# A change to a kernel

A Trainium2 kernel in Tile. Each change is traced through the code before it is run; then its result is given, and at the end why.

## The inputs

From the reference program:

~~~python
kernel_name = 'mk_xattn_ffn_d1_seqx_r4_a1f975'
~~~

The reference program's inputs, by name, type and shape:

~~~text
x: float32 [4, 512, 512]
ctx_1024: float32 [4, 512, 256]
L0_xattn_Wq: float32 [512, 512]
L0_xattn_bq: float32 [512]
L0_xattn_Wk: float32 [256, 512]
L0_xattn_bk: float32 [512]
L0_xattn_Wv: float32 [256, 512]
L0_xattn_bv: float32 [512]
L0_xattn_Wkv_dca: float32 [256, 1024]
L0_xattn_bkv_dca: float32 [1024]
L0_xattn_qn_w: float32 [32]
L0_xattn_qn_b: float32 [32]
L0_xattn_kn_w: float32 [32]
L0_xattn_kn_b: float32 [32]
L0_xattn_kn_dca_w: float32 [32]
L0_xattn_kn_dca_b: float32 [32]
L0_xattn_Wo: float32 [512, 512]
L0_xattn_bo: float32 [512]
L0_ffn_gate_w: float32 [64, 512]
L0_ffn_w_gate: float32 [64, 352, 512]
L0_ffn_w_up: float32 [64, 352, 512]
L0_ffn_w_down: float32 [64, 512, 352]
L0_ffn_sh_gate: float32 [704, 512]
L0_ffn_sh_up: float32 [704, 512]
L0_ffn_sh_down: float32 [512, 704]
~~~

## The kernel

This version passes the check below. Parts that the changes do not touch are left out, as marked.

~~~python
from contextlib import ExitStack
import concourse.bass as bass
import concourse.tile as tile
from concourse import mybir
from concourse.masks import make_identity, make_upper_triangular
from concourse._compat import with_exitstack
F32 = mybir.dt.float32
I32 = mybir.dt.int32
U32 = mybir.dt.uint32
AF = mybir.ActivationFunctionType
ALU = mybir.AluOpType
AX = mybir.AxisListType
P = 128
B, S, D = 4, 512, 512
SC, KD = 512, 256
DCA = 16
SM = SC - DCA
H, HD = 16, 32
NT = B * S // P
TB = S // P
NC = D // P
E, F, TOPK = 64, 352, 6
CAP = 2 * ((B * S * TOPK + E - 1) // E)
CT = CAP // P
NCOL = E * CT
NSLOT = E * CAP
FS = 704
FC = [(0, 128), (128, 128), (256, 96)]
FSC = [(i * P, min(P, FS - i * P)) for i in range((FS + P - 1) // P)]
SCALE = HD ** -0.5
LN_EPS, QK_EPS = 1e-5, 1e-6
WIDTHS = (160, 192, 224, 256, CAP)
HALF = P // 2
BEFORE = 2
FAR = float(1 << 20)
@with_exitstack
def xattn_moe_kernel(ctx, tc, a, out):
    nc = tc.nc
    const = ctx.enter_context(tc.tile_pool(name="const", bufs=1))
    keep = ctx.enter_context(tc.tile_pool(name="keep", bufs=1))
    dram = ctx.enter_context(tc.tile_pool(name="dram", bufs=1, space=bass.MemoryType.DRAM))
    h2_d = dram.tile([B * S, D], F32, name="h2_d")
    list_d = [dram.tile([NSLOT, 1], I32, name=f"list_d{k}") for k in range(TOPK)]
    eo_d = dram.tile([NSLOT, D], F32, name="eo_d")
    acc = keep.tile([P, NT, D], F32, name="acc")
    nc.sync.dma_start(acc[:, 0, :], a["x"][0:P, :])
    ident = const.tile([P, P], F32, name="ident")
    make_identity(nc, ident)
    before = const.tile([P, P], F32, name="before")
    make_upper_triangular(nc, before, val=1.0, diag=False)
    ones = const.tile([P, P], F32, name="ones")
    nc.gpsimd.memset(ones, 1.0)
    mhalf = const.tile([P, H], F32, name="mhalf")
    nc.gpsimd.memset(mhalf, -0.5)
    expert_id = const.tile([P, E], F32, name="expert_id")
    nc.gpsimd.iota(expert_id, pattern=[[1, E]], base=0, channel_multiplier=0,
                   allow_small_or_imprecise_dtypes=True)
    token_id = const.tile([P, NT], I32, name="token_id")
    nc.gpsimd.iota(token_id, pattern=[[P, NT]], base=0, channel_multiplier=1)
    zero_i = const.tile([P, NCOL], I32, name="zero_i")
    nc.gpsimd.memset(zero_i, 0)
    for k in range(TOPK):
        nc.gpsimd.dma_start(list_d[k].rearrange("(p c) o -> p (c o)", p=P), zero_i)
    slot_get = keep.tile([P, NT, TOPK], I32, name="slot_get")
    top_w = keep.tile([P, NT, TOPK], F32, name="top_w")
    taken = keep.tile([P, E], F32, name="taken")
    nc.gpsimd.memset(taken, 0.0)
    def layernorm_of(pool, src, tag):
        st = pool.tile([P, 6], F32, tag=tag + "_st", name=tag + "_st")
        nc.vector.bn_stats(st, src)
        mv = pool.tile([P, 2], F32, tag=tag + "_mv", name=tag + "_mv")
        nc.vector.bn_aggr(mv, st)
        ve = pool.tile([P, 1], F32, tag=tag + "_ve", name=tag + "_ve")
        nc.vector.tensor_scalar(ve, mv[:, 1:2], LN_EPS, None, ALU.add)
        r = pool.tile([P, 1], F32, tag=tag + "_r", name=tag + "_r")
        nc.gpsimd.tensor_tensor(r, ve, mhalf[:, :1], ALU.pow)
        return mv[:, 0:1], r
    slabs = ctx.enter_context(tc.tile_pool(name="slabs", bufs=8))
    def slab(*shape):
        n = 1
        for m in shape:
            n *= m
        names = "abc"[:len(shape)]
        return slabs.tile([P, NC * D], F32, tag="slab", name="slab")[:, :n].rearrange(
            f"p ({' '.join(names)}) -> p {' '.join(names)}", **dict(zip(names, shape)))
    sh_gu, sh_down = [], []
    def load_shared():
        for c in range(NC):
            sh_gu.append(slab(2 * FS))
            nc.sync.dma_start(sh_gu[-1], a["sh_guT"][c * P:(c + 1) * P, :])
        for f in range(0, len(FSC), 3):
            sh_down.append(slab(3, D))
            full = min(3, FS // P - f)
            nc.sync.dma_start(sh_down[-1][:, :full, :],
                              a["sh_downT"][f * P:(f + full) * P, :].rearrange("(c p) n -> p c n", p=P))
            if full < 3:
                nc.sync.dma_start(sh_down[-1][:FS % P, full, :], a["sh_downT"][(f + full) * P:, :])
    def swiglu(get, fc, f0, fn, hid, xT):
        def product(dst, w0):
            for c in range(NC):
                nc.tensor.matmul(dst, sh_gu[c][:, w0:w0 + P], xT[:, c, :], start=c == 0, stop=c == NC - 1)
        pg, pu = get.pair()
        product(pg, f0)
        if fn == P:
            product(pu, FS + FS % P + f0)
        else:
            pu = pg[fn:]
        sg = get.sg()
        nc.scalar.activation(sg[:fn], pg[:fn], AF.Silu)
        nc.vector.tensor_tensor(hid[fc // 3][:fn, fc % 3, :], sg[:fn], pu[:fn], ALU.mult)
    def shared(b, get):
        hin = get.hin()
        nc.sync.dma_start(hin, h2_d[b * S:(b + 1) * S, :].rearrange("(m p) n -> p m n", p=P))
        yield
        xT = slab(NC, S)
        for d in range(NC):
            tp = get.tp()
            for m in range(TB):
                nc.tensor.transpose(tp[:, m * P:(m + 1) * P], hin[:, m, d * P:(d + 1) * P], ident)
            nc.vector.tensor_copy(xT[:, d, :], tp)
        hid = [get.hid() for _ in range(0, len(FSC), 3)]
        for fc, (f0, fn) in enumerate(FSC):
            yield
            swiglu(get, fc, f0, fn, hid, xT)
        for m in range(TB):
            yield
            pd = get.pd()
            for fc, (f0, fn) in enumerate(FSC):
                nc.tensor.matmul(pd, hid[fc // 3][:fn, fc % 3, m * P:(m + 1) * P], sh_down[fc // 3][:fn, fc % 3, :],
                                 start=fc == 0, stop=fc == len(FSC) - 1)
            t = b * TB + m
            nc.vector.tensor_tensor(acc[:, t, :], pd, acc[:, t, :], ALU.add)
    with ExitStack() as att:
        wts = att.enter_context(tc.tile_pool(name="wts", bufs=1))
        w2 = att.enter_context(tc.tile_pool(name="w2", bufs=2))
        small = att.enter_context(tc.tile_pool(name="small", bufs=4))
        ps_s = att.enter_context(tc.tile_pool(name="ps_s", bufs=2, space=bass.MemoryType.PSUM))
        ps_x = att.enter_context(tc.tile_pool(name="ps_x", bufs=2, space=bass.MemoryType.PSUM))
        ps_m = att.enter_context(tc.tile_pool(name="ps_m", bufs=1, space=bass.MemoryType.PSUM))
        ps_c = att.enter_context(tc.tile_pool(name="ps_c", bufs=1, space=bass.MemoryType.PSUM))
        wq = slab(NC, D)
        wkv, wkvd = slab(2, KD // P, D), slab(2, KD // P, D)
        wk, wv, wkd, wvd = wkv[:, 0], wkv[:, 1], wkvd[:, 0], wkvd[:, 1]
        kv_rows = slab(4, 1, D)
        wo = wts.tile([P, NC, D], F32, name="wo")
        gate = wts.tile([P, NC, E], F32, name="gate")
        rows = {n: wts.tile([P, 1, D], F32, name=n) for n in ("bq", "bo")}
        rows.update((n, kv_rows[:, i]) for i, n in enumerate(("bk", "bv", "bkd", "bvd")))
        lnp = wts.tile([P, 6], F32, name="lnp")
        yd = wts.tile([B * DCA, KD], F32, name="yd")
        ys = {}
        def load_y(b):
            for i in range(SC // P):
                ys[b, i] = w2.tile([P, KD], F32, tag="y", name="y", bufs=5)
                nc.sync.dma_start(ys[b, i], a["ctx"][b * SC + i * P:b * SC + (i + 1) * P, :])
        def load_w(eng, dst, n):
            eng.dma_start(dst, a[n].rearrange("(c p) n -> p c n", p=P))
        def load_row(eng, n):
            eng.dma_start(rows[n][:, 0, :], a[n].partition_broadcast(P))
# ... lines 160 to 178 left out
        def centred(w, n):
            v = w.rearrange("p c (h d) -> p (c h) d", d=HD)
            m = small.tile([P, NC * H], F32, tag="ce", name="ce")[:, :n * H]
            nc.vector.tensor_reduce(m, v, AX.X, ALU.add)
            nc.vector.tensor_scalar(m, m, -1.0 / HD, None, ALU.mult)
            nc.vector.tensor_tensor(v, v, m.unsqueeze(2).to_broadcast([P, n * H, HD]), ALU.add)
# ... lines 185 to 188 left out
        def bank():
            return ps_x.tile([P, 512], F32, tag="x", name="x")
        def wide_bank():
            return ps_m.tile([P, 512], F32, tag="mm", name="mm")
        def transposes(src, n, m=P):
            tp = bank().rearrange("p (c n) -> p c n", n=P)
            for c in range(n):
                nc.tensor.transpose(tp[:, c, :m], src[:, c * P:(c + 1) * P], ident[:m, :m])
            return tp[:, :n, :m]
        def head_norm(dst, ps, bias, j, rest, m=P):
            cen = w2.tile([P, D], F32, tag="hn_cen", name="hn_cen")
            nc.vector.tensor_tensor(cen[:m], ps[:m], bias[:m, 0, :], ALU.add)
            sq = w2.tile([P, D], F32, tag="hn_sq", name="hn_sq")
# ... lines 202 to 204 left out
            var = small.tile([P, H], F32, tag="hn_var", name="hn_var")
            nc.vector.tensor_reduce(var[:m], sq[:m].rearrange("p (h d) -> p h d", h=H), AX.X, ALU.add)
            nc.vector.tensor_scalar(var[:m], var[:m], 1.0 / HD, QK_EPS, ALU.mult, ALU.add)
            r = small.tile([P, H], F32, tag="hn_r", name="hn_r")
# ... lines 209 to 215 left out
            nc.scalar.activation(dst, tp, AF.Identity, bias=lnp[:, j + 1:j + 2], scale=lnp[:, j:j + 1])
        def project(ps, lT, w, m=P, part=None):
            n = w.shape[1]
            for c in range(n) if part is None else range(part * n // 2, (part + 1) * n // 2):
                nc.tensor.matmul(ps[:m], lT[:, c, :], w[:, c, :], start=c == 0, stop=c == n - 1)
        vd = wts.tile([B * DCA, D], F32, name="vd")
        kTd = wts.tile([P, B, NC, NC * DCA], F32, name="kTd")
        nc.gpsimd.memset(kTd, 0.0)
        def tails():
# ... lines 225 to 227 left out
            ydT = w2.tile([P, KD // P, m], F32, tag="ydT", name="ydT", bufs=1)
# ... lines 229 to 237 left out
            kd = w2.tile([P, NC, m], F32, tag="kd", name="kd", bufs=1)
# ... lines 239 to 243 left out
        def context_tile(b, i, kT, kv):
            y = ys.pop((b, i))
            yT = w2.tile([P, KD // P, P], F32, tag="yT", name="yT")
# ... lines 247 to 260 left out
        def query_tile(t, qT, made_tail):
            xn = w2.tile([P, D], F32, tag="xn", name="xn", bufs=1)
# ... lines 263 to 267 left out
            xnT = w2.tile([P, NC, P], F32, tag="xnT", name="xnT", bufs=1)
# ... lines 269 to 285 left out
            nd = small.tile([P, H], F32, tag="nd", name="nd")
# ... lines 287 to 293 left out
        def scores(g, qT, kT):
            pss = []
            for r in range(NC):
                if r % 2 == 0:
                    pss.append(ps_s.tile([P, 2, SC], F32, tag="ps", name="ps"))
                nc.tensor.matmul(pss[-1][:, r % 2, :SM], qT[r * HD:(r + 1) * HD, g, :],
                                 kT[r * HD:(r + 1) * HD, g, :SM], start=True, stop=True)
            nm = small.tile([P, NC], F32, tag="nm", name="nm")
            return pss, nm
        def maximum(pss, nm, i):
            nc.vector.tensor_reduce(nm[:, 2 * i:2 * i + 2], pss[i][:, :, :SM], AX.X, ALU.max, negate=True)
        def exponentials(pr, pss, nm, sm, g, i):
            for r in (2 * i, 2 * i + 1):
                nc.scalar.activation(pr[:, r, :SM], pss[i][:, r % 2, :SM], AF.Exp, bias=nm[:, r:r + 1],
                                     accum_out=sm[:, g * NC + r:g * NC + r + 1])
        def mix_tail(pr, g, pd, rd, sm):
            hs = slice(g * NC, (g + 1) * NC)
            f = small.tile([P, NC], F32, tag="f", name="f")
            nc.vector.tensor_tensor(f, sm[:, hs], rd[:, hs], ALU.mult)
            nc.vector.tensor_tensor(pr[:, :, SM:], pd[:, hs, :], f.unsqueeze(2).to_broadcast([P, NC, DCA]),
                                    ALU.mult)
        def turned(pr, c):
            tp = bank().rearrange("p (h n) -> p h n", n=P)
            for r in range(NC):
                nc.tensor.transpose(tp[:, r, :], pr[:, r, c * P:(c + 1) * P], ident)
            return tp
        def copied(tp, engine):
            pT = w2.tile([P, NC, P], F32, tag="pT", name="pT", bufs=5)
            (engine.copy if engine is nc.scalar else engine.tensor_copy)(pT, tp)
            return pT
        def values(pc, g, c, pT, kv):
            for r in range(NC):
                h = g * NC + r
                nc.tensor.matmul(pc[r * HD:(r + 1) * HD, g, :], kv[:, c, h * HD:(h + 1) * HD], pT[:, r, :],
                                 start=c == 0, stop=c == SC // P - 1)
        def inverse_sums(sm):
            rs = small.tile([P, H], F32, tag="rs", name="rs")
            nc.vector.reciprocal(rs, sm)
            wide = w2.tile([P, H, HD], F32, tag="wide", name="wide", bufs=1)
            nc.gpsimd.tensor_copy(wide, rs.unsqueeze(2).to_broadcast([P, H, HD]))
            return wide
        def finish(t, pc, wide):
            pb = transposes(wide.rearrange("p h d -> p (h d)"), NC)
            rb = w2.tile([P, NC, P], F32, tag="rb", name="rb", bufs=1)
            nc.scalar.copy(rb, pb)
            cT = w2.tile([P, NC, P], F32, tag="cT", name="cT", bufs=1)
            nc.vector.tensor_tensor(cT, pc, rb, ALU.mult)
            yield
            po = wide_bank()
            project(po, cT, wo, part=0)
            yield
            project(po, cT, wo, part=1)
            nc.vector.tensor_tensor(acc[:, t, :], po, acc[:, t, :], ALU.add)
            mean, r = layernorm_of(small, acc[:, t, :], "ln2")
            h2 = w2.tile([P, D], F32, tag="h2", name="h2")
            nc.gpsimd.tensor_scalar(h2, acc[:, t, :], mean, r, ALU.subtract, ALU.mult)
            nc.sync.dma_start(h2_d[t * P:(t + 1) * P, :], h2)
            yield
            yield
            yield
            hT = w2.tile([P, NC, P], F32, tag="hT", name="hT", bufs=1)
            nc.scalar.copy(hT, transposes(h2, NC))
            yield
            yield
            pl = bank()
            project(pl[:, :E], hT, gate)
            nm = small.tile([P, 1], F32, tag="r_nm", name="r_nm")
            nc.vector.tensor_reduce(nm, pl[:, :E], AX.X, ALU.max, negate=True)
            ex = small.tile([P, E], F32, tag="r_ex", name="r_ex")
            se = small.tile([P, 1], F32, tag="r_se", name="r_se")
# ... lines 364 to 366 left out
            top = small.tile([P, 8], F32, tag="r_top", name="r_top")
            nc.vector.max(top, ex)
            ti = small.tile([P, 8], U32, tag="r_ti", name="r_ti")
            nc.vector.max_index(ti, top, ex)
            tf = small.tile([P, 8], F32, tag="r_tf", name="r_tf")
            nc.vector.tensor_copy(tf, ti)
            hot = w2.tile([P, TOPK, E], F32, tag="r_hot", name="r_hot")
            nc.vector.tensor_tensor(hot, expert_id.unsqueeze(1).to_broadcast([P, TOPK, E]),
                                    tf[:, :TOPK].unsqueeze(2).to_broadcast([P, TOPK, E]), ALU.is_equal)
            goes = small.tile([P, E], F32, tag="r_goes", name="r_goes")
            nc.vector.tensor_reduce(goes, hot.rearrange("p k e -> p e k"), AX.X, ALU.add)
            yield
            yield
            re = small.tile([P, 1], F32, tag="r_re", name="r_re")
            nc.vector.reciprocal(re, se)
            nc.vector.tensor_scalar(top[:, :TOPK], top[:, :TOPK], re, None, ALU.mult)
            ws = small.tile([P, 1], F32, tag="r_ws", name="r_ws")
            nc.vector.tensor_reduce(ws, top[:, :TOPK], AX.X, ALU.add)
            nc.vector.tensor_scalar(ws, ws, 1e-20, None, ALU.add)
            rw = small.tile([P, 1], F32, tag="r_rw", name="r_rw")
# ... lines 387 to 390 left out
            nc.vector.tensor_tensor(hot, hot, pp[:, :E].unsqueeze(1).to_broadcast([P, TOPK, E]), ALU.mult)
            nc.gpsimd.tensor_tensor(taken, taken, goes, ALU.add)
            yield
            place = small.tile([P, TOPK], F32, tag="r_place", name="r_place")
            nc.vector.tensor_reduce(place, hot, AX.X, ALU.add)
            slot = small.tile([P, TOPK], F32, tag="r_slot", name="r_slot")
            nc.vector.scalar_tensor_tensor(slot, tf[:, :TOPK], float(CAP), place, ALU.mult, ALU.add)
            far = small.tile([P, TOPK], F32, tag="r_far", name="r_far")
            nc.vector.tensor_scalar(far, place, float(CAP), FAR, ALU.is_ge, ALU.mult)
            nc.vector.tensor_tensor(slot, slot, far, ALU.add)
            put = small.tile([P, TOPK], I32, tag="r_put", name="r_put")
            nc.vector.tensor_copy(put, slot)
            nc.vector.tensor_scalar(slot_get[:, t, :], slot, float(NSLOT - 1), None, ALU.min)
            has = small.tile([P, TOPK], F32, tag="r_has", name="r_has")
            nc.vector.tensor_scalar(has, slot, float(NSLOT), rw, ALU.is_lt, ALU.mult)
            nc.vector.tensor_tensor(top_w[:, t, :], top[:, :TOPK], has, ALU.mult)
            for k in range(TOPK):
                if k % 2 == 0:
                    yield
                nc.gpsimd.indirect_dma_start(
                    out=list_d[k][:, :],
                    out_offset=bass.IndirectOffsetOnAxis(ap=put[:, k:k + 1], axis=0),
                    in_=token_id[:, t:t + 1], in_offset=None,
                    bounds_check=NSLOT - 1, oob_is_err=False)
        def new_context():
            return slab(NC, SC), slab(SC // P, D)
        def new_query():
            return w2.tile([P, NC, P], F32, tag="qT", name="qT")
        def run(gens):
            left = []
            for g in gens:
                try:
                    next(g)
                    left.append(g)
                except StopIteration:
                    pass
            return left
        def new_tail():
            return (w2.tile([P, H, DCA], F32, tag="pd", name="pd"),
                    small.tile([P, H], F32, tag="rd", name="rd"), small.tile([P, H], F32, tag="sm", name="sm"))
        kvs, qTs, tail = {0: new_context()}, {}, {}
        def query(t):
            qTs[t] = new_query()
            tail[t] = new_tail()
            return query_tile(t, qTs[t], tail[t])
        def context(b, i):
            if i == 0:
                kvs[b] = new_context()
            return context_tile(b, i, *kvs[b])
# ... lines 440 to 454 left out
        step = [0]
        side = []
        def beside():
            side.extend((n, make()) for n, make in begin.pop(step[0], ()))
            last = owner[step[0] % per_tile]
            for part in sorted(side, key=lambda p: p[0] == last):
                if next(part[1], side) is side:
                    side.remove(part)
            step[0] += 1
        def load_batch(b):
            for tn in range(b * TB, (b + 1) * TB):
                nc.sync.dma_start(acc[:, tn, :], a["x"][tn * P:(tn + 1) * P, :])
            load_y(b)
        load_batch(1)
        engines = {mybir.EngineType.PE, mybir.EngineType.Activation, mybir.EngineType.DVE, mybir.EngineType.Pool}
        with tc.manual_schedule(engines=engines):
            new = scores(0, qTs[0], kvs[0][0])
            pr = w2.tile([P, NC, SC], F32, tag="pr", name="pr")
# ... lines 473 to 475 left out
            for u, (t, g) in enumerate(units):
                b, i = divmod(t, TB)
                pd, rd, sm = tail[t]
                if g == 0:
                    pc = ps_c.tile([P, NC, P], F32, tag="pc", name="pc")
# ... lines 481 to 488 left out
                if u + 1 < len(units):
                    tn, gn = units[u + 1]
                    new = scores(gn, qTs[tn], kvs[tn // TB][0])
                    pr = w2.tile([P, NC, SC], F32, tag="pr", name="pr")
                pT = [copied(turned(pr_u, c), nc.scalar) for c in range(2)]
                if u + 1 < len(units):
                    maximum(*new, 0)
                    maximum(*new, 1)
                    exponentials(pr, *new, tail[tn][2], gn, 0)
                beside()
                pT.append(copied(turned(pr_u, 2), nc.scalar))
                pT.append(copied(turned(pr_u, 3), nc.vector))
                if u + 1 < len(units):
                    exponentials(pr, *new, tail[tn][2], gn, 1)
                for c in range(2):
                    values(pc, g, c, pT[c], kvs[b][1])
                if g < NC - 1:
                    beside()
                for c in range(2, SC // P):
                    values(pc, g, c, pT[c], kvs[b][1])
                if g == NC - 1:
                    side.append(("finish", finish(t, pc, wide)))
                    beside()
            class Here:
                hin = hid0 = staticmethod(lambda: w2.tile([P, NC, SC], F32, tag="pr", name="pr"))
                hid = staticmethod(lambda: Here.hid0()[:, :3, :])
                sg = staticmethod(lambda: w2.tile([P, NC, P], F32, tag="pT", name="pT", bufs=5).rearrange(
                    "p a b -> p (a b)"))
                pair = staticmethod(lambda: (lambda ps: (ps[:, 0, :], ps[:, 1, :]))(
                    ps_s.tile([P, 2, SC], F32, tag="ps", name="ps")))
                pd = staticmethod(lambda: ps_s.tile([P, 2, SC], F32, tag="ps", name="ps")[:, 0, :])
                tp = staticmethod(bank)
            work = shared(0, Here)
            next(work)
            for steps, fill in ((2, 2), (10, 1), (2, 1), (3, 1)):
                for _ in range(steps):
                    beside()
                for _ in range(fill):
                    next(work)
            while side:
                beside()
            for _ in work:
                pass
    swp = ctx.enter_context(tc.tile_pool(name="swp", bufs=1))
    ewp = ctx.enter_context(tc.tile_pool(name="ewp", bufs=2))
    m2 = ctx.enter_context(tc.tile_pool(name="m2", bufs=2))
    cgp = ctx.enter_context(tc.tile_pool(name="cgp", bufs=6))
    psum = ctx.enter_context(tc.tile_pool(name="psum", bufs=1, space=bass.MemoryType.PSUM))
    banks = {n: [psum.tile([P, 512], F32, name=f"{n}{i}") for i in range(2)] for n in ("pg", "pu", "tx", "pd")}
    turn = dict.fromkeys(banks, 0)
    def bank(name):
        turn[name] ^= 1
        return banks[name][turn[name]]
    class There:
        hin = staticmethod(lambda: slab(TB, D))
        hid = staticmethod(lambda: m2.tile([P, CT, D], F32, tag="eo", name="eo"))
        sg = staticmethod(lambda: m2.tile([P, 512], F32, tag="sg", name="sg"))
        pair = staticmethod(lambda: (bank("pg"), bank("pu")))
        pd = staticmethod(lambda: bank("pd"))
        tp = staticmethod(lambda: bank("tx"))
    def up_weights(e):
        wgu = ewp.tile([P, NC, 2 * F], F32, tag="wgu", name="wgu")
        nc.sync.dma_start(wgu, a["w_gu"][e])
        return wgu
    def down_weights(e):
        wd = ewp.tile([P, len(FC), D], F32, tag="wd", name="wd")
        nf = F // P
        nc.sync.dma_start(wd[:, :nf, :], a["w_down"][e, :nf * P, :].rearrange("(c p) n -> p c n", p=P))
        nc.sync.dma_start(wd[:F - nf * P, nf, :], a["w_down"][e, nf * P:, :])
        return wd
    lists = swp.tile([P, NCOL], I32, name="lists")
    kind_i = swp.tile([P, E], I32, name="kind_i")
    def plan():
        tl = bank("tx")
        for r0 in range(0, NCOL, P):
            rn = min(P, NCOL - r0)
            li = m2.tile([P, TOPK, P], I32, tag="li", name="li", bufs=1)
            for k in range(TOPK):
                nc.scalar.dma_start(li[:rn, k, :], list_d[k].rearrange("(r p) o -> r (p o)", p=P)[r0:r0 + rn, :])
            lf = m2.tile([P, P], F32, tag="lf", name="lf")
            nc.vector.tensor_reduce(lf[:rn, :], li[:rn].rearrange("p k n -> p n k"), AX.X, ALU.add)
            nc.tensor.transpose(tl[:, r0:r0 + rn], lf[:rn, :], ident[:rn, :rn])
        nc.vector.tensor_copy(lists, tl[:, :NCOL])
        total = bank("tx")
        nc.tensor.matmul(total[:, :E], ones, taken, start=True, stop=True)
        over = swp.tile([P, len(WIDTHS) - 1, E], F32, name="over")
        for i, w in enumerate(WIDTHS[:-1]):
            nc.vector.tensor_scalar(over[:, i, :], total[:, :E], float(w), None, ALU.is_gt)
        kind_f = swp.tile([P, E], F32, name="kind_f")
        nc.vector.tensor_reduce(kind_f, over.rearrange("p w e -> p e w"), AX.X, ALU.add)
        nc.vector.tensor_copy(kind_i, kind_f)
    def tokens(e):
        xg = []
        for c in range(CT):
            x = m2.tile([P, D], F32, tag=f"xg{c}", name=f"xg{c}")
            nc.gpsimd.indirect_dma_start(
                out=x[:, :], out_offset=None, in_=h2_d[:, :],
                in_offset=bass.IndirectOffsetOnAxis(ap=lists[:, e * CT + c:e * CT + c + 1], axis=0))
            xg.append(x)
        return xg
    PE = mybir.EngineType.PE
    def where_over(n, kind, work, else_work):
        k = sum(w <= n for w in WIDTHS)
        if k == 0:
            work()
        else:
            with tc.If(kind >= k) as cmp:
                work()
            with cmp.Else():
                else_work()
    def by_width(kind, work, lo=0, hi=len(WIDTHS)):
        if hi - lo == 1:
            work(WIDTHS[lo])
            return
        mid = (lo + hi) // 2
        with tc.If(kind < mid) as cmp:
            by_width(kind, work, lo, mid)
        with cmp.Else():
            by_width(kind, work, mid, hi)
    def turned_tokens(xg, kind):
        xT = m2.tile([P, NC, CAP], F32, tag="xT", name="xT")
# ... lines 610 to 614 left out
            def turn():
                for d in range(NC):
                    nc.tensor.transpose(tp[:, d, :], xg[c][:, d * P:(d + 1) * P], ident)
# ... lines 618 to 621 left out
    UP = F + n2 - HALF
    def gate_up_product(dst, w0, wgu, xT, n):
        for c in range(NC):
            nc.tensor.matmul(dst[:, :n], wgu[:, c, w0:w0 + P], xT[:, c, :n], start=c == 0, stop=c == NC - 1)
    def gate_up(hid, fc, wgu, xT, kind):
        f0, _ = FC[fc]
        pg, pu = bank("pg"), bank("pu")
        def both(n):
            gate_up_product(pg, f0, wgu, xT, n)
            gate_up_product(pu, UP + f0, wgu, xT, n)
        by_width(kind, both)
        sg = m2.tile([P, 512], F32, tag="sg", name="sg")
        nc.scalar.activation(sg[:, :CAP], pg[:, :CAP], AF.Silu)
        nc.vector.tensor_tensor(hid[:, fc, :CAP], sg[:, :CAP], pu[:, :CAP], ALU.mult)
    def gate_up_last(hid, wgu, xT, kind):
        ph, pg = bank("pu"), bank("pg")
        def both(n):
            gate_up_product(pg, f2, wgu, xT, n)
            for c in range(NC // 2):
                for i in range(2):
                    nc.tensor.matmul(ph[i * HALF:(i + 1) * HALF, :n], wgu[:, i * NC // 2 + c, UP + f2:UP + f2 + HALF],
                                     xT[:, i * NC // 2 + c, :n], start=c == 0, stop=c == NC // 2 - 1)
        by_width(kind, both)
        sg = m2.tile([P, 512], F32, tag="sg", name="sg")
        nc.scalar.activation(sg[:n2, :CAP], pg[:n2, :CAP], AF.Silu)
        nc.vector.tensor_tensor(hid[HALF:n2, 2, :CAP], sg[HALF:n2, :CAP], pg[n2:, :CAP], ALU.mult)
        uh = m2.tile([HALF, CAP], F32, tag="uh", name="uh", bufs=1)
# ... lines 649 to 651 left out
    def down(e, hid, wd, kind):
        eo = m2.tile([P, CT, D], F32, tag="eo", name="eo")
        rows = eo_d[e * CAP:(e + 1) * CAP, :]
        def part(pd, m, fc):
            fn = FC[fc][1]
            nc.tensor.matmul(pd, hid[:fn, fc, m * P:(m + 1) * P], wd[:fn, fc, :],
                             start=fc == 0, stop=fc == len(FC) - 1)
        def half(pd, i):
            for fc, (f0, fn) in enumerate(FC):
                for d in range(2):
                    nc.tensor.matmul(pd[d * HALF:(d + 1) * HALF, i * D // 2:(i + 1) * D // 2],
                                     hid[:fn, fc, P + i * HALF:P + (i + 1) * HALF],
                                     wd[:fn, fc, d * D // 2:(d + 1) * D // 2],
                                     start=fc == 0, stop=fc == len(FC) - 1)
        def little(dst, rows):
            nc.tensor.matmul(dst[:, :32], rows, wd[:, 0, :32], start=True, stop=True)
        pd0, pd1 = banks["pd"]
        part(pd0, 0, 0)
        yield
        part(pd0, 0, 1)
        where_over(2 * P, kind, lambda: [part(pd1, 2, fc) for fc in range(len(FC))],
                   lambda: little(pd1, hid[:, 0, 2 * P:]))
        nc.scalar.copy(eo[:, 2, :], pd1)
        yield
        half(pd1, 0)
        where_over(P + HALF, kind, lambda: half(pd1, 1), lambda: little(pd1[:HALF, D // 2:], hid[:, 0, P:P + HALF]))
        nc.scalar.copy(eo[:, 1, :], pd1)
        for d in range(2):
            nc.sync.dma_start(rows[P:2 * P, d * D // 2:(d + 1) * D // 2].rearrange("(i p) n -> p i n", p=HALF),
                              eo[d * HALF:(d + 1) * HALF, 1, :].rearrange("p (i n) -> p i n", i=2))
        part(pd0, 0, 2)
        nc.scalar.copy(eo[:, 0, :], pd0)
        nc.sync.dma_start(rows.rearrange("(m p) n -> p m n", p=P)[:, ::2, :], eo[:, ::2, :])
        yield
    before_experts = [shared(b, There) for b in range(1, BEFORE)]
    for work in before_experts:
        next(work)
    plan()
    held = up_weights(0)
    wd = down_weights(0)
    for work in before_experts:
        for _ in work:
            pass
    kinds = [nc.values_load(kind_i[0:1, e:e + 1], engines=[PE], min_val=0, max_val=len(WIDTHS) - 1,
                            skip_runtime_bounds_check_because="a sum of len(WIDTHS) - 1 comparisons")
             for e in range(E)]
    xg = {e: tokens(e) for e in range(2)}
    turned = turned_tokens(xg.pop(0), kinds[0])
    xT = next(turned)
    for _ in turned:
        pass
    rest = iter(())
    with tc.manual_schedule(engines={PE}):
        for e in range(E):
            wgu, xT_e = held, xT
            if e + 1 < E:
                held = up_weights(e + 1)
            if e + 2 < E:
                xg[e + 2] = tokens(e + 2)
            hid = m2.tile([P, len(FC), CAP], F32, tag="ehid", name="ehid")
            turned = turned_tokens(xg.pop(e + 1), kinds[e + 1]) if e + 1 < E else iter(())
            gate_up(hid, 0, wgu, xT_e, kinds[e])
            xT = next(turned, None)
            next(turned, None)
            next(rest, None)
            next(turned, None)
            gate_up(hid, 1, wgu, xT_e, kinds[e])
            next(rest, None)
            gate_up_last(hid, wgu, xT_e, kinds[e])
            next(rest, None)
            rest = down(e, hid, wd, kinds[e])
            if e + 1 < E:
                wd = down_weights(e + 1)
        for _ in rest:
            pass
    left = {t: TOPK + (t >= BEFORE * TB) for t in range(NT)}
    def added(t):
        left[t] -= 1
        if not left[t]:
            nc.sync.dma_start(out[t * P:(t + 1) * P, :], acc[:, t, :])
    places = [(cgp, "g")] * 6 + [(m2, f"xg{c}") for c in range(CT)] * 2
    ahead = len(places) - 2
    gathered = []
    def gather(t, k):
        pool, tag = places[len(gathered) % len(places)]
        g = pool.tile([P, D], F32, tag=tag, name=tag)
        nc.gpsimd.indirect_dma_start(
            out=g[:, :], out_offset=None, in_=eo_d[:, :],
            in_offset=bass.IndirectOffsetOnAxis(ap=slot_get[:, t, k:k + 1], axis=0))
        gathered.append((t, k, g))
    def combine(rows):
        ready = iter(rows)
        for i in range(len(rows)):
            while len(gathered) < min(i + ahead, len(rows)):
                gather(*next(ready))
            t, k, g = gathered[i]
            nc.vector.scalar_tensor_tensor(acc[:, t, :], g, top_w[:, t, k:k + 1], acc[:, t, :],
                                           ALU.mult, ALU.add)
            added(t)
            yield
    late = range(BEFORE, B)
    whole = [t for b in range(BEFORE) for t in range(b * TB, (b + 1) * TB)]
    tiles = []
    for i, b in enumerate(late):
        tiles += whole[i * len(whole) // len(late):(i + 1) * len(whole) // len(late)] + list(
            range(b * TB, (b + 1) * TB))
    sums = combine([(t, k) for t in tiles for k in range(TOPK)])
    steps = len(late) * (len(FSC) + TB)
    done = 0
    for b in late:
        for n, _ in enumerate(shared(b, There)):
            if n < 2:
                continue
            if n > len(FSC) + 1:
                added(b * TB + n - len(FSC) - 2)
            done += 1
            for _ in range(NT * TOPK * done // (steps - 4) - NT * TOPK * (done - 1) // (steps - 4)):
                next(sums, None)
        added(b * TB + TB - 1)
    for _ in sums:
        pass
def kernel(**inputs):
    import numpy as np
    import concourse.bacc as bacc
    from concourse.bass_utils import run_bass_kernel_spmd
    i = {n: np.asarray(v) for n, v in inputs.items()}
    x_, f_ = "L0_xattn_", "L0_ffn_"
    def k_v(w):
        w = w.reshape(w.shape[:-1] + (H, 2, HD))
        return [w[..., j, :].reshape(w.shape[:-3] + (D,)) for j in range(2)]
    def experts(w):
        return w.reshape(E, F, NC, P).transpose(0, 3, 2, 1)
    host = {
        "x": i["x"].reshape(B * S, D),
        "ctx": i["ctx_1024"].reshape(B * SC, KD),
        "wq": i[x_ + "Wq"], "bq": i[x_ + "bq"],
        "wo": i[x_ + "Wo"], "bo": i[x_ + "bo"],
        "gate_wT": i[f_ + "gate_w"].T,
        "w_down": i[f_ + "w_down"].transpose(0, 2, 1),
        "sh_gateT": i[f_ + "sh_gate"].T, "sh_upT": i[f_ + "sh_up"].T, "sh_downT": i[f_ + "sh_down"].T,
    }
    gate, up = experts(i[f_ + "w_gate"]), experts(i[f_ + "w_up"])
    f = FC[-1][0]
    host["w_gu"] = np.concatenate([gate, up[..., f + HALF:], up[..., :f + HALF]], axis=3)
    host["sh_guT"] = np.concatenate([host.pop("sh_gateT"), np.roll(host.pop("sh_upT"), FS % P, axis=1)], axis=1)
    host["wk"], host["wv"] = k_v(np.concatenate([i[x_ + "Wk"], i[x_ + "Wv"]], axis=1))
    host["bk"], host["bv"] = k_v(np.concatenate([i[x_ + "bk"], i[x_ + "bv"]]))
    host["wkd"], host["wvd"] = np.split(i[x_ + "Wkv_dca"], 2, axis=1)
    host["bkd"], host["bvd"] = np.split(i[x_ + "bkv_dca"], 2)
    host["lnp"] = np.stack([np.tile(i[x_ + n], P // HD) for n in
                            ("qn_w", "qn_b", "kn_w", "kn_b", "kn_dca_w", "kn_dca_b")], axis=1)
    nc = bacc.Bacc("TRN2", target_bir_lowering=False, num_devices=1)
    arrays, aps = {}, {}
    for n, v in host.items():
        v = np.ascontiguousarray(v)
        arrays[f"in_{n}"] = v
        aps[n] = nc.dram_tensor(f"in_{n}", v.shape, mybir.dt.from_np(v.dtype), kind="ExternalInput").ap()
    out = nc.dram_tensor("out", (B * S, D), F32, kind="ExternalOutput").ap()
    with tile.TileContext(nc) as tc:
        xattn_moe_kernel(tc, aps, out)
    r = run_bass_kernel_spmd(nc, [arrays], core_ids=[0])
    return r.results[0]["out"].reshape(B, S, D)
~~~

## The check

Each version is built for the chip and then run in the instruction-level simulator with its race detector on. The run must end, and the outputs must be finite and agree with the reference within bounds. A version can fail by a data race, a semaphore race, a deadlock, NaN or inf, wrong values, a read of memory that it has not written, or a refusal by the build. The simulator fills memory that was never written with NaN and refuses most reads of bytes that still belong to an earlier tile. Tile gives a tile its slot at its first write; tiles of one tag take their slots in the order in which the code first writes them, while other ready work may be reordered; a deadlock over slots is found when the kernel is built. The race detector takes semaphore waits and drains, with what follows from them, as order. Queue order serves between TensorE's matmuls and transposes, except in the row-tile case below; on another engine it does not order a compute instruction's write after an earlier compute instruction's read, whatever the distance. It also counts as data races, when nothing orders them, two engines on one PSUM bank and 32-partition quadrant, reads included; two matmuls from different row tiles of one tiling mode into one bank and quadrant; and two Pool instructions in which different Q7 cores both read or both write the same 16 partitions, the cores being counted from each operand's start partition. A wait on an engine's compute instruction covers its earlier compute instructions. Most reads of SBUF or PSUM bytes last written under another tensor's name are refused, padding included.

## Change 1, to the kernel above

~~~diff
--- before.py
+++ after.py
@@ -40,6 +40,7 @@
     keep = ctx.enter_context(tc.tile_pool(name="keep", bufs=1))
     dram = ctx.enter_context(tc.tile_pool(name="dram", bufs=1, space=bass.MemoryType.DRAM))
     h2_d = dram.tile([B * S, D], F32, name="h2_d")
+    h2T_d = dram.tile([D, B * S], F32, name="h2T_d")
     list_d = [dram.tile([NSLOT, 1], I32, name=f"list_d{k}") for k in range(TOPK)]
     eo_d = dram.tile([NSLOT, D], F32, name="eo_d")
     acc = keep.tile([P, NT, D], F32, name="acc")
@@ -95,41 +96,37 @@
                               a["sh_downT"][f * P:(f + full) * P, :].rearrange("(c p) n -> p c n", p=P))
             if full < 3:
                 nc.sync.dma_start(sh_down[-1][:FS % P, full, :], a["sh_downT"][(f + full) * P:, :])
-    def swiglu(get, fc, f0, fn, hid, xT):
+    def shared(b, get):
+        xT = slab(NC, S)
+        nc.sync.dma_start(xT, h2T_d.rearrange("(c p) n -> p c n", p=P)[:, :, b * S:(b + 1) * S])
+        yield
+        hid = [get.hid() for _ in range(0, len(FSC), 3)]
         def product(dst, w0):
             for c in range(NC):
                 nc.tensor.matmul(dst, sh_gu[c][:, w0:w0 + P], xT[:, c, :], start=c == 0, stop=c == NC - 1)
-        pg, pu = get.pair()
-        product(pg, f0)
-        if fn == P:
-            product(pu, FS + FS % P + f0)
-        else:
-            pu = pg[fn:]
-        sg = get.sg()
-        nc.scalar.activation(sg[:fn], pg[:fn], AF.Silu)
-        nc.vector.tensor_tensor(hid[fc // 3][:fn, fc % 3, :], sg[:fn], pu[:fn], ALU.mult)
-    def shared(b, get):
-        hin = get.hin()
-        nc.sync.dma_start(hin, h2_d[b * S:(b + 1) * S, :].rearrange("(m p) n -> p m n", p=P))
-        yield
-        xT = slab(NC, S)
-        for d in range(NC):
-            tp = get.tp()
-            for m in range(TB):
-                nc.tensor.transpose(tp[:, m * P:(m + 1) * P], hin[:, m, d * P:(d + 1) * P], ident)
-            nc.vector.tensor_copy(xT[:, d, :], tp)
-        hid = [get.hid() for _ in range(0, len(FSC), 3)]
         for fc, (f0, fn) in enumerate(FSC):
-            yield
-            swiglu(get, fc, f0, fn, hid, xT)
+            pg, pu = get.pair()
+            product(pg, f0)
+            if fn == P:
+                product(pu, FS + FS % P + f0)
+            else:
+                pu = pg[fn:]
+            yield
+            sg = get.sg()
+            nc.scalar.activation(sg[:fn], pg[:fn], AF.Silu)
+            nc.vector.tensor_tensor(hid[fc // 3][:fn, fc % 3, :], sg[:fn], pu[:fn], ALU.mult)
+            yield
         for m in range(TB):
-            yield
             pd = get.pd()
             for fc, (f0, fn) in enumerate(FSC):
                 nc.tensor.matmul(pd, hid[fc // 3][:fn, fc % 3, m * P:(m + 1) * P], sh_down[fc // 3][:fn, fc % 3, :],
                                  start=fc == 0, stop=fc == len(FSC) - 1)
             t = b * TB + m
             nc.vector.tensor_tensor(acc[:, t, :], pd, acc[:, t, :], ALU.add)
+            yield
+    swp = ctx.enter_context(tc.tile_pool(name="swp", bufs=1))
+    lists = swp.tile([P, NCOL], I32, name="lists")
+    kind_i = swp.tile([P, E], I32, name="kind_i")
     with ExitStack() as att:
         wts = att.enter_context(tc.tile_pool(name="wts", bufs=1))
         w2 = att.enter_context(tc.tile_pool(name="w2", bufs=2))
@@ -353,6 +350,7 @@
             yield
             hT = w2.tile([P, NC, P], F32, tag="hT", name="hT", bufs=1)
             nc.scalar.copy(hT, transposes(h2, NC))
+            nc.sync.dma_start(h2T_d.rearrange("(c p) n -> p c n", p=P)[:, :, t * P:(t + 1) * P], hT)
             yield
             yield
             pl = bank()
@@ -412,6 +410,30 @@
                     out_offset=bass.IndirectOffsetOnAxis(ap=put[:, k:k + 1], axis=0),
                     in_=token_id[:, t:t + 1], in_offset=None,
                     bounds_check=NSLOT - 1, oob_is_err=False)
+        def plan():
+            rounds = [(r0, min(P, NCOL - r0)) for r0 in range(0, NCOL, P)]
+            li = [w2.tile([P, TOPK, P], I32, tag="li", name="li") for _ in rounds]
+            for l, (r0, rn) in zip(li, rounds):
+                for k in range(TOPK):
+                    nc.sync.dma_start(l[:rn, k, :], list_d[k].rearrange("(r p) o -> r (p o)", p=P)[r0:r0 + rn, :])
+            total = bank()
+            nc.tensor.matmul(total[:, :E], ones, taken, start=True, stop=True)
+            over = swp.tile([P, len(WIDTHS) - 1, E], F32, name="over")
+            for i, w in enumerate(WIDTHS[:-1]):
+                nc.vector.tensor_scalar(over[:, i, :], total[:, :E], float(w), None, ALU.is_gt)
+            kind_f = swp.tile([P, E], F32, name="kind_f")
+            nc.vector.tensor_reduce(kind_f, over.rearrange("p w e -> p e w"), AX.X, ALU.add)
+            nc.vector.tensor_copy(kind_i, kind_f)
+            yield
+            lf = w2.tile([P, NC, P], F32, tag="pT", name="pT", bufs=5)
+            for i, (r0, rn) in enumerate(rounds):
+                nc.vector.tensor_reduce(lf[:rn, i, :], li[i][:rn].rearrange("p k n -> p n k"), AX.X, ALU.add)
+            yield
+            tl = bank()
+            for i, (r0, rn) in enumerate(rounds):
+                nc.tensor.transpose(tl[:, r0:r0 + rn], lf[:rn, i, :], ident[:rn, :rn])
+            nc.vector.tensor_copy(lists, tl[:, :NCOL])
+            yield
         def new_context():
             return slab(NC, SC), slab(SC // P, D)
         def new_query():
@@ -510,26 +532,31 @@
                     side.append(("finish", finish(t, pc, wide)))
                     beside()
             class Here:
-                hin = hid0 = staticmethod(lambda: w2.tile([P, NC, SC], F32, tag="pr", name="pr"))
-                hid = staticmethod(lambda: Here.hid0()[:, :3, :])
+                hid = staticmethod(lambda: w2.tile([P, NC, SC], F32, tag="pr", name="pr")[:, :3, :])
                 sg = staticmethod(lambda: w2.tile([P, NC, P], F32, tag="pT", name="pT", bufs=5).rearrange(
                     "p a b -> p (a b)"))
                 pair = staticmethod(lambda: (lambda ps: (ps[:, 0, :], ps[:, 1, :]))(
                     ps_s.tile([P, 2, SC], F32, tag="ps", name="ps")))
                 pd = staticmethod(lambda: ps_s.tile([P, 2, SC], F32, tag="ps", name="ps")[:, 0, :])
-                tp = staticmethod(bank)
+            def advance(steps, n):
+                for _ in range(n):
+                    next(steps, None)
+            (_, oldest), (_, older), (_, newer) = side
+            advance(oldest, 1)
             work = shared(0, Here)
             next(work)
-            for steps, fill in ((2, 2), (10, 1), (2, 1), (3, 1)):
-                for _ in range(steps):
-                    beside()
-                for _ in range(fill):
-                    next(work)
-            while side:
-                beside()
-            for _ in work:
-                pass
-    swp = ctx.enter_context(tc.tile_pool(name="swp", bufs=1))
+            for n_older, n_newer in ((5, 2), (4, 0), (0, 3), (0, 2), (0, 4), (0, 2)):
+                next(work)
+                advance(older, n_older)
+                advance(newer, n_newer)
+                next(work)
+            advance(newer, 4)
+            lists_made = plan()
+            for _ in range(TB):
+                next(lists_made, None)
+                next(work)
+            for steps in (oldest, older, newer, lists_made, work):
+                assert next(steps, None) is None
     ewp = ctx.enter_context(tc.tile_pool(name="ewp", bufs=2))
     m2 = ctx.enter_context(tc.tile_pool(name="m2", bufs=2))
     cgp = ctx.enter_context(tc.tile_pool(name="cgp", bufs=6))
@@ -540,12 +567,10 @@
         turn[name] ^= 1
         return banks[name][turn[name]]
     class There:
-        hin = staticmethod(lambda: slab(TB, D))
         hid = staticmethod(lambda: m2.tile([P, CT, D], F32, tag="eo", name="eo"))
         sg = staticmethod(lambda: m2.tile([P, 512], F32, tag="sg", name="sg"))
         pair = staticmethod(lambda: (bank("pg"), bank("pu")))
         pd = staticmethod(lambda: bank("pd"))
-        tp = staticmethod(lambda: bank("tx"))
     def up_weights(e):
         wgu = ewp.tile([P, NC, 2 * F], F32, tag="wgu", name="wgu")
         nc.sync.dma_start(wgu, a["w_gu"][e])
@@ -556,27 +581,6 @@
         nc.sync.dma_start(wd[:, :nf, :], a["w_down"][e, :nf * P, :].rearrange("(c p) n -> p c n", p=P))
         nc.sync.dma_start(wd[:F - nf * P, nf, :], a["w_down"][e, nf * P:, :])
         return wd
-    lists = swp.tile([P, NCOL], I32, name="lists")
-    kind_i = swp.tile([P, E], I32, name="kind_i")
-    def plan():
-        tl = bank("tx")
-        for r0 in range(0, NCOL, P):
-            rn = min(P, NCOL - r0)
-            li = m2.tile([P, TOPK, P], I32, tag="li", name="li", bufs=1)
-            for k in range(TOPK):
-                nc.scalar.dma_start(li[:rn, k, :], list_d[k].rearrange("(r p) o -> r (p o)", p=P)[r0:r0 + rn, :])
-            lf = m2.tile([P, P], F32, tag="lf", name="lf")
-            nc.vector.tensor_reduce(lf[:rn, :], li[:rn].rearrange("p k n -> p n k"), AX.X, ALU.add)
-            nc.tensor.transpose(tl[:, r0:r0 + rn], lf[:rn, :], ident[:rn, :rn])
-        nc.vector.tensor_copy(lists, tl[:, :NCOL])
-        total = bank("tx")
-        nc.tensor.matmul(total[:, :E], ones, taken, start=True, stop=True)
-        over = swp.tile([P, len(WIDTHS) - 1, E], F32, name="over")
-        for i, w in enumerate(WIDTHS[:-1]):
-            nc.vector.tensor_scalar(over[:, i, :], total[:, :E], float(w), None, ALU.is_gt)
-        kind_f = swp.tile([P, E], F32, name="kind_f")
-        nc.vector.tensor_reduce(kind_f, over.rearrange("p w e -> p e w"), AX.X, ALU.add)
-        nc.vector.tensor_copy(kind_i, kind_f)
     def tokens(e):
         xg = []
         for c in range(CT):
@@ -683,15 +687,15 @@
         nc.scalar.copy(eo[:, 0, :], pd0)
         nc.sync.dma_start(rows.rearrange("(m p) n -> p m n", p=P)[:, ::2, :], eo[:, ::2, :])
         yield
-    before_experts = [shared(b, There) for b in range(1, BEFORE)]
-    for work in before_experts:
-        next(work)
-    plan()
+    others = {b: shared(b, There) for b in range(1, B)}
+    next(others[1])
     held = up_weights(0)
     wd = down_weights(0)
-    for work in before_experts:
-        for _ in work:
+    for b in range(1, BEFORE):
+        for _ in others[b]:
             pass
+    for b in range(BEFORE, B):
+        next(others[b])
     kinds = [nc.values_load(kind_i[0:1, e:e + 1], engines=[PE], min_val=0, max_val=len(WIDTHS) - 1,
                             skip_runtime_bounds_check_because="a sum of len(WIDTHS) - 1 comparisons")
              for e in range(E)]
@@ -701,7 +705,7 @@
     for _ in turned:
         pass
     rest = iter(())
-    with tc.manual_schedule(engines={PE}):
+    with tc.manual_schedule(engines=engines):
         for e in range(E):
             wgu, xT_e = held, xT
             if e + 1 < E:
@@ -724,52 +728,55 @@
                 wd = down_weights(e + 1)
         for _ in rest:
             pass
-    left = {t: TOPK + (t >= BEFORE * TB) for t in range(NT)}
-    def added(t):
-        left[t] -= 1
-        if not left[t]:
-            nc.sync.dma_start(out[t * P:(t + 1) * P, :], acc[:, t, :])
-    places = [(cgp, "g")] * 6 + [(m2, f"xg{c}") for c in range(CT)] * 2
-    ahead = len(places) - 2
-    gathered = []
-    def gather(t, k):
-        pool, tag = places[len(gathered) % len(places)]
-        g = pool.tile([P, D], F32, tag=tag, name=tag)
-        nc.gpsimd.indirect_dma_start(
-            out=g[:, :], out_offset=None, in_=eo_d[:, :],
-            in_offset=bass.IndirectOffsetOnAxis(ap=slot_get[:, t, k:k + 1], axis=0))
-        gathered.append((t, k, g))
-    def combine(rows):
-        ready = iter(rows)
-        for i in range(len(rows)):
-            while len(gathered) < min(i + ahead, len(rows)):
-                gather(*next(ready))
-            t, k, g = gathered[i]
-            nc.vector.scalar_tensor_tensor(acc[:, t, :], g, top_w[:, t, k:k + 1], acc[:, t, :],
-                                           ALU.mult, ALU.add)
-            added(t)
-            yield
-    late = range(BEFORE, B)
-    whole = [t for b in range(BEFORE) for t in range(b * TB, (b + 1) * TB)]
-    tiles = []
-    for i, b in enumerate(late):
-        tiles += whole[i * len(whole) // len(late):(i + 1) * len(whole) // len(late)] + list(
-            range(b * TB, (b + 1) * TB))
-    sums = combine([(t, k) for t in tiles for k in range(TOPK)])
-    steps = len(late) * (len(FSC) + TB)
-    done = 0
-    for b in late:
-        for n, _ in enumerate(shared(b, There)):
-            if n < 2:
-                continue
-            if n > len(FSC) + 1:
-                added(b * TB + n - len(FSC) - 2)
-            done += 1
-            for _ in range(NT * TOPK * done // (steps - 4) - NT * TOPK * (done - 1) // (steps - 4)):
-                next(sums, None)
-        added(b * TB + TB - 1)
-    for _ in sums:
-        pass
+        left = {t: TOPK + (t >= BEFORE * TB) for t in range(NT)}
+        def added(t):
+            left[t] -= 1
+            if not left[t]:
+                nc.sync.dma_start(out[t * P:(t + 1) * P, :], acc[:, t, :])
+        places = [(cgp, "g")] * 6 + [(m2, f"xg{c}") for c in range(CT)] * 2
+        gathered = []
+        def gather(t, k):
+            pool, tag = places[len(gathered) % len(places)]
+            g = pool.tile([P, D], F32, tag=tag, name=tag)
+            nc.gpsimd.indirect_dma_start(
+                out=g[:, :], out_offset=None, in_=eo_d[:, :],
+                in_offset=bass.IndirectOffsetOnAxis(ap=slot_get[:, t, k:k + 1], axis=0))
+            gathered.append((t, k, g))
+        def combine(rows):
+            ready = iter(rows)
+            for i in range(len(rows)):
+                while len(gathered) < min(i + len(places), len(rows)):
+                    gather(*next(ready))
+                t, k, g = gathered[i]
+                nc.vector.scalar_tensor_tensor(acc[:, t, :], g, top_w[:, t, k:k + 1], acc[:, t, :],
+                                               ALU.mult, ALU.add)
+                added(t)
+                yield
+        late = range(BEFORE, B)
+        whole = [t for b in range(BEFORE) for t in range(b * TB, (b + 1) * TB)]
+        tiles = []
+        for i, b in enumerate(late):
+            tiles += whole[i * len(whole) // len(late):(i + 1) * len(whole) // len(late)] + list(
+                range(b * TB, (b + 1) * TB))
+        sums = combine([(t, k) for t in tiles for k in range(TOPK)])
+        slices = len(FSC) + TB
+        behind = len(places) - 2
+        done = 0
+        for i, b in enumerate(late):
+            for n, _ in enumerate(others[b]):
+                if n < 2 * len(FSC):
+                    if n % 2 == 0:
+                        continue
+                    step = i * slices + n // 2 + 1
+                else:
+                    m = n - 2 * len(FSC)
+                    added(b * TB + m)
+                    step = i * slices + len(FSC) + m + 1
+                while done < NT * TOPK * step // (len(late) * slices) - behind:
+                    next(sums)
+                    done += 1
+        for _ in sums:
+            pass
 def kernel(**inputs):
     import numpy as np
     import concourse.bacc as bacc
~~~

### Trace

1. Hunks in order.
- `h2T_d`, a DRAM tile [512, 2048].
- `shared`: `hin` and its transposes go. `xT` is one slab filled by DMA from `h2T_d`. The product and the Silu of a slice become two generator steps, and each yield follows its work.
- `swp` with `lists` and `kind_i` opens before `att`.
- `finish`: a DMA of `hT` into `h2T_d`.
- `plan` moves into attention: tags `li` (2 bufs) and `pT`, and `ps_x` banks.
- Tail of attention: hand-set counts replace `beside()`.
- `There` loses `hin` and `tp`, so `tx` is no longer written by `shared`.
- `others` holds batches 1 to 3, and `xT` of batches 2 and 3 is loaded before the experts.
- The second `manual_schedule` takes four engines and now encloses the combine, with 12 gathers ahead instead of 10.

2. Layout of `h2T_d`. `transposes(h2, NC)` gives `hT[p, c, n] = h2[n, c*128+p]`. The DMA writes row c*128+p, columns t*128..t*128+127. The read puts row c*128+p, columns b*512.. into `xT[p, c, :]`, which is what `sh_gu[c][:, w0:w0 + P]` contracts with. For batch 0 the tiles t=0..3 wrote it, and for batch 3 the tiles 12..15. All 16 `finish` generators must pass the `hT` step before the matching read. Batch 0 is long past, and batches 1..3 are read after attention. DRAM tiles are tracked, so the read waits for completion rather than queue position, which the Trainium skill requires of a DMA that reads another's output.

3. Is `hT` (bufs=1) overwritten under its DMA? The next `hT` needs the slot released by all accessors, the DMA included. Both are in earlier program order, so no cycle arises.

4. Slabs, 8 slots. `sh_gu` takes 4 and `sh_down` takes 2 (6 slices, step 3), leaving 2. `xT` of batch 0 follows the last `values` of batch 3's context. Batch 1 takes the other slot. Batches 2 and 3 are first written after `for _ in others[b]` has emitted every reader of batch 1. At the experts 6+2=8 slots are held, and nobody asks for a ninth.

5. `shared` by hand. Yields: 1 + 6*2 + 4 = 17. Batch 0: `next(work)` once, twelve times in the six rounds, four times in the `TB` loop: 17, then the assert ends it. `hid` takes two `pr` tiles of 2 bufs, and all earlier `pr` readers are emitted. The last slice has `fn`=64, so `pu = pg[64:]` stays inside the same tile across the yield. In between, `finish` draws only on `bank()` and `wide_bank()`, so `ps_s` is untouched.

6. `(_, oldest), (_, older), (_, newer) = side` demands exactly three entries. `beside()` runs 8 times per tile, so at the end the finishes of tiles 13, 14, 15 have had 17, 9 and 1 steps. The new code gives 1, 9 (5+4) and 17 (2+0+3+2+0... to be redone next).

7. Correction of that sum: 2+0+3+2+4+2 = 13, plus 4 is 17. All three totals come to 18. The old code gave the last finish 1+2+10+2+3 = 18 as well. Printed yields in `finish` number 2+3+2+2+1+3 = 13; lines 364 to 366 and 387 to 390 are left out, and so is the setup of `begin` (440 to 454). With fewer than 17 yields tile 13's finish would have left `side` earlier, and only another entry could make three. The printed lines do not settle this; the passing code's 17 steps and the three matching totals speak for 18. It stays as the main doubt. The asserts cannot fire, since a yield gives None too.

8. Order among finishes. `taken` is read and updated in each one. `older` gets its nine steps in the first two rounds, while `newer` is then at step 3. So `taken` sees tile 13, 14, 15 in order, and tags such as `r_ex` are first written in the same order.

9. `plan` starts after `advance(newer, 4)`, hence after the last `indirect_dma_start` if step 7 holds. `rounds` = (0,128), (128,64). `li[1][:64]` is written by six DMAs, and only `[:rn]` is read. `lf[:64, 1, :]` transposes to `tl[:, 128:192]`, and `lf[:128, 0, :]` to `tl[:, 0:128]`. All 192 columns are written before the copy. `total` reads `taken` after its last add. `plan` has 3 yields and 4 calls.

10. Who now writes `tx` before it is read? The shared transposes and `plan` used to fill both banks. In `turned_tokens` (partly left out) chunks 0 and 1 have n = 0 and 128, below 160, so `where_over` has k=0 and `work()` runs unconditionally, writing 4*128 columns. If chunks go in ascending order, banks alternate and chunk 2 falls on a bank that chunk 0 filled. The order itself is unseen. `pg`, `pu`, `pd` are still filled by batch 1: six pairs (pu on five, both banks met) and four `pd`.

11. Program order on four engines over the experts. `xg` of e+2 reuses the slot of e, turned in iteration e-1. `wd` of e+1 reuses e-1, whose three `rest` steps are done. `ehid`, `xT`, `eo`, `sg` likewise have only earlier readers. No writer waits on a later instruction.

12. Combine. Gather j is emitted at i = j-11 and reuses the place of j-12, whose `scalar_tensor_tensor` was emitted at i-1. Gather 12 takes `g` slot 0 after sum 0; gather 18 takes the `xg0` slot of gather 6; gather 95 comes at i=84. This closes exactly, with no spare.

13. Counts in the last loop. Each generator has 16 yields left: n=0..11 slices, 12..15 outputs. Step 3 gives 14-10 = 4 sums, step 20 gives 96-10 = 86, so `next(sums)` never runs dry, and the final loop takes 10. `added(b*TB+m)` comes after the add of m. `left` is 7 for t≥8, met by 6 sums and one call, so each output row leaves once and after its last add.

14. Space. In attention `li` adds 6144 bytes and `swp` about 2304. Tiles are hidden there, so no total forms. The expert phase shrinks, by `li` and `lf`.

15. Weighing. No race, cycle or unwritten read appears in the printed code. The riskiest new access is the twelfth gather ahead into a reused slot, closed by `min(i + len(places), len(rows))` running after sum i-1. Remaining doubts are the three-way unpack, the chunk order on `tx` and attention's space. The forecast is a pass.

Verdict before the run: it passes the check (chance of passing: 70 in 100).

### Result

The version passed the check.

## Why change 1 passed

A near version deadlocked:

~~~text
DeadlockException: Deadlock detected!
Tile slab_7424 (needed by I-7425, InstDMACopy from kernel.py::101) is waiting for a slot of tag 'slab' (without tag= or offset=, a tile's tag is its name) of pool 'slabs' (bufs=8); all of that tag's slots are held by slab_6296, slab_6298, slab_6300, slab_6302, slab_6304, slab_6306, slab_7323, slab_7422.
Tile pr_7232 (needed by I-7234, InstDMACopy from kernel.py::419) is waiting for a slot of tag 'pr' (without tag= or offset=, a tile's tag is its name) of pool 'w2' (bufs=2); all of that tag's slots are held by pr_7019, pr_7020.
If the tiles on a line above must be live at the same time, raise bufs= for their tag or give some of them another tag.
[cut]
~~~

From that version to this one:

~~~diff
--- before.py
+++ after.py
@@ -413,6 +413,5 @@
         def plan():
             rounds = [(r0, min(P, NCOL - r0)) for r0 in range(0, NCOL, P)]
-            li = [w2.tile([P, NC, SC], F32, tag="pr", name="pr").bitcast(I32).rearrange("p a b -> p (a b)")[
-                :, :TOPK * P].rearrange("p (k n) -> p k n", k=TOPK) for _ in rounds]
+            li = [w2.tile([P, TOPK, P], I32, tag="li", name="li") for _ in rounds]
             for l, (r0, rn) in zip(li, rounds):
                 for k in range(TOPK):
~~~

The delicate place is where `plan` interleaves with batch 0's shared work. `hid` takes both `pr` slots (`bufs=2`, two tiles for six slices), and each `pd` group reads both, up to m=3. `for _ in range(TB): next(lists_made, None); next(work)` puts `plan`'s list DMAs before m=0, its `tensor_reduce` before m=1 and its `nc.tensor.transpose` before m=2 and m=3. Under `tc.manual_schedule` PE keeps that order.

In the near version `li` took tag `pr`. The message shows `pr_7232`, needed by a DMA, waiting while `pr_7019` and `pr_7020` hold the tag; those are likely the two `hid` tiles. Their release needs the m=2 and m=3 matmuls. Those stand behind the transpose, which needs `lf`, which needs `li`: a cycle. `slab_7424` is likely batch 3's `xT`, stuck downstream behind batch 1's.

Here `li = [w2.tile([P, TOPK, P], I32, tag="li", name="li") for _ in rounds]` has a tag of its own. `w2` gives two buffers by default, and `rounds` has two entries, so neither `li` tile waits for `hid`. The rule comes from the message and the stated slot behaviour: a slot is free only after its last reader, and a kept engine order can make that reader wait on the new tile.

On a chip. No chip run of this version is shown, and a pass in the simulator leaves that open.

The trace in hindsight. The forecast was right. The wrong partial sum in step 6 is flagged there and put right in step 7: 2+0+3+2+4+2 = 13, plus 4 is 17. Recounted and right: 17 yields of `shared`, 13 printed yields of `finish`, 12 places, 96 sums with 86 before the last loop, 6144 and 2304 bytes.

No step decided the slot question. Step 5 saw both `pr` slots taken by `hid`, and step 9 followed `li` for bytes written, but neither asked which slots `li` needs while `hid` lives. Step 15 ranked the gather instead.

Step 5's claim on `finish` and steps 7 and 10 lean on left-out lines. The pass settles the three-way unpack, the `tx` reads and attention's space.

To carry over. When work is moved between steps of another generator under `manual_schedule`, list which tiles hold each tag at that point. Then check that no new tile needs a slot whose last reader is issued, on a kept engine, after an instruction that needs the new tile, directly or through another tile.
